# A change to a kernel

A Trainium2 kernel in raw Bass. Each change is traced through the code before it is run; then its result is given, and at the end why.

## The inputs

From the reference program:

~~~python
kernel_name = 'mk_flamingo_gated_d2_seqx_r8_4fc3f5'
~~~

The reference program's inputs, by name, type and shape:

~~~text
x: float32 [16, 128, 128]
ctx_1024: float32 [16, 120, 128]
g_xattn: float32 [2]
g_ffn: float32 [2]
L0_xattn_Wq: float32 [128, 128]
L0_xattn_bq: float32 [128]
L0_xattn_Wk: float32 [128, 128]
L0_xattn_bk: float32 [128]
L0_xattn_Wv: float32 [128, 128]
L0_xattn_bv: float32 [128]
L0_xattn_Wo: float32 [128, 128]
L0_xattn_bo: float32 [128]
L0_ffn_norm_scale: float32 [128]
L0_ffn_wg: float32 [128, 16]
L0_ffn_bg: float32 [16]
L0_ffn_w1: float32 [16, 128, 256]
L0_ffn_b1: float32 [16, 256]
L0_ffn_w2: float32 [16, 128, 128]
L0_ffn_b2: float32 [16, 128]
L1_xattn_Wq: float32 [128, 128]
L1_xattn_bq: float32 [128]
L1_xattn_Wk: float32 [128, 128]
L1_xattn_bk: float32 [128]
L1_xattn_Wv: float32 [128, 128]
L1_xattn_bv: float32 [128]
L1_ffn_W_exp: float32 [128, 512]
L1_ffn_b_exp: float32 [512]
L1_ffn_up_weights: float32 [9, 256, 2, 2]
L1_ffn_up_bias: float32 [512]
L1_ffn_down_weights: float32 [9, 256, 2, 2]
L1_ffn_W_con: float32 [512, 128]
L1_ffn_b_con: float32 [128]
L1_ffn_down_bias: float32 [128]
~~~

## The kernel

This version passes the check below. Parts that the changes do not touch are left out, as marked.

~~~python
from contextlib import ExitStack
import numpy as np
import concourse.bass as bass
from concourse import mybir
F32 = mybir.dt.float32
F32R = mybir.dt.float32r
ALU = mybir.AluOpType
ACT = mybir.ActivationFunctionType
AX = mybir.AxisListType
P = 128
GB = 4
LIMIT = 7.0
ALPHA = 1.702
EPS = 1e-5
GELU_LIMIT = float(LIMIT / (1.0 + np.exp(-ALPHA * LIMIT)))
class Own:
    def __init__(self, eng, sem):
        self.eng, self.sem, self.n, self.base = eng, sem, 0, 0
    def then_wait(self, ins):
        ins.then_inc(self.sem, 1)
        self.n += 1
        self.eng.wait_ge(self.sem, self.base + self.n)
    def mark(self, ins):
        ins.then_inc(self.sem, 1)
        self.n += 1
    def wait(self):
        self.eng.wait_ge(self.sem, self.base + self.n)
def flamingo_layers(nc, a, out):
    NT, NB, D = a["x"].shape
    M = a["ctx_1024"].shape[2]
    E = a["L0_ffn_wg"].shape[1]
    HD = 8
    H = D // HD
    HG = 4
    HR = H // HG
    G = NB // GB
    GT = GB * NT
    HID = a["L1_ffn_W_exp"].shape[1]
    STAGES = a["flies"].shape[0] // 2
# ... lines 40 to 45 stand in the diff
    with ExitStack() as ctx:
        def sb(name, shape, dt=F32):
            return ctx.enter_context(nc.sbuf_tensor(name, shape, dt))
        def sem(name):
            return ctx.enter_context(nc.semaphore(name))
        x_sb = sb("x_sb", [P, NB, D])
        xr = sb("xr", [P, NB, D])
        v_all = sb("v_all", [M, NB, 2 * D])
        v1_all = v_all[:, :, D:2 * D]
# ... lines 55 to 59 left out
        stats = sb("stats", [P, NB, 6])
        mean = sb("mean", [P, NB])
        rr = sb("rr", [P, 2, NB])
        rstd, rms = rr[:, 0, :], rr[:, 1, :]
        warm = sb("warm", [P, 2])
        rings = sb("rings", [P, 7, 2, GT])
        ident = sb("ident", [P, P])
# ... lines 67 to 72 left out
        rows = sb("rows", [P, 5 * D + 4 + E])
# ... lines 74 to 81 left out
        tg = sb("tg", [P, 4])
# ... lines 83 to 86 left out
        xn = sb("xn", [P, GB, D])
        xnt = sb("xnt", [P, GT])
        kt_row = sb("kt_row", [P, G, GB * M])
        qt_row = sb("qt_row", [P, 2, GT])
# ... lines 91 to 130 left out
        cs = sb("cs", [P, 5, 2, NB])
        minus_half = sb("minus_half", [P, 1])
        bw = sb("bw", [P, 2, 2 * HID])
# ... lines 134 to 136 left out
        ubs = sb("ubs", [HC, 3, P])
        ubx = sb("ubx", [P, 3, HC])
        ubw = sb("ubw", [HC, (STAGES - 2) * 2 * P])
# ... lines 140 to 146 stand in the diff
        OF = (2, 3, 0, 1)
        def score_bank(b, n):
            return bank[(HG * b + n) % 3]
        def turned_bank(b, gg):
            return bank[3 + (HG * b + gg) % 3]
        names = """ld_x0 ld_x1 ld_x2 ld_x3 ld_wa ld_wb ld_kb ld_small ld_w2 ld_moe ld_ffn ld_ub ctx_ld0 ctx_ld1 ctx_ld2 ctx_ld3 id_rdy consts qs_zero which_rdy ks_fill pick_rdy
            tanh_rdy xr_rdy xn_rdy xn_turned bvb_rdy bo_mm v1_rdy xnt_rdy
            k0_mm kt_rdy k1_mm k1_rdy v_mm v_rdy q_mm qt_rdy ks_ld0 ks_ld1 qs_ld0 qs_ld1
            s_mm nt_rdy nt_turned mxr_rdy mx_ld0 mx_ld1 bo_rdy st_mm exp_rdy v_st pv_mm ot_rdy ot_turned on_rdy on_turned ont_rdy o_mm x1_rdy
# ... lines 156 to 164 stand in the diff
        def pipelined(eng, body):
            for g in range(G):
                body(g)
        def first(g):
            return isinstance(g, int) and g == 0
        def last(g):
            return isinstance(g, int) and g == G - 1
        def high(g):
            return xhl[:, :, :].rearrange("p s c -> p (s c)")[:, bass.ds((g % 2) * 2 * GT, GT)]
        def low(g):
            return xhl[:, :, :].rearrange("p s c -> p (s c)")[:, bass.ds((g % 2) * 2 * GT + GT, GT)]
        block = ctx.enter_context(nc.Block())
        @block.sync
        def _(sp):
# ... lines 179 to 181 left out
            sp.dma_start(wt[:, 0:4, :], a["weights"][:, 0:4, :]).then_inc(s["ld_wa"], 16)
            rows_in(0)
            sp.dma_start(wt[:, 4:NW, :], a["weights"][:, 4:NW, :]).then_inc(s["ld_wb"], 16)
# ... lines 185 to 189 left out
            sp.dma_start(ubs[:, 0, :], a["L1_ffn_b_exp"]).then_inc(s["ld_ub"], 16)
            sp.dma_start(ubw[:, :], a["flies_chunks"]).then_inc(s["ld_ub"], 16)
# ... lines 192 to 204 left out
            sp.wait_ge(s["ks_fill"], 1)
            sp.wait_ge(s["kt_rdy"], 1)
            stack_k(0)
            sp.dma_start(wdn[:, :, :].rearrange("p c d -> p (c d)"), a["L1_ffn_W_con"]).then_inc(s["ld_ffn"], 16)
            sp.dma_start(bfly[:, 0, :], a["L1_ffn_W_exp"]).then_inc(s["ld_ffn"], 16)
            sp.dma_start(wg_sb[:, :], a["L0_ffn_wg"]).then_inc(s["ld_moe"], 16)
            sp.dma_start(b2_sb[:, :], a["L0_ffn_b2"]).then_inc(s["ld_moe"], 16)
            sp.wait_ge(s["qs_zero"], 1)
            sp.wait_ge(s["qt_rdy"], 1)
            stack_q(0)
            sp.wait_ge(s["kt_rdy"], 2)
            stack_k(1)
            sp.wait_ge(s["qt_rdy"], 2)
            stack_q(1)
            def stack_max(b):
                sp.wait_ge(s["mxr_rdy"], b + 1)
                sp.dma_start(qs[HD:P:32, (b // GB) % 2, :, b % GB * P:(b % GB + 1) * P], mxr[:, b % 2, :]
                             ).then_inc(s[f"mx_ld{b % 2}"], 16)
            for b in range(NB):
                stack_max(b)
                g = b // GB + 1
                if b == 2:
                    sp.wait_ge(s["xr_rdy"], G)
                    sp.dma_start(w2_sb[:, :, :], a["L0_ffn_w2"]).then_inc(s["ld_w2"], 16)
                if b % GB == 0 and 2 <= g < G:
                    sp.wait_ge(s["kt_rdy"], g + 1)
                    sp.wait_ge(s["st_mm"], (g - 1) * GB * HG)
                    stack_k(g)
# ... lines 233 to 243 stand in the diff
            own.mark(pool.memset(minus_half[:, :], -0.5))
            own.then_wait(pool.memset(ident[:, :], 0.0))
            pool.affine_select(out=ident[:, :], in_=ident[:, :], compare_op=ALU.not_equal, fill=1.0,
                               base=0, pattern=[[-1, P]], channel_multiplier=1).then_inc(s["id_rdy"], 1)
            own.mark(pool.memset(vst[:, :, :, :], 0.0))
            pool.memset(qs[:, :, :, :], 0.0).then_inc(s["qs_zero"], 1)
            own.wait()
# ... lines 251 to 255 left out
            def fetch(n):
                if n < NQ:
                    src = a["L0_ffn_w1"][:, 4 * n:4 * n + 4, :, :]
                    dst = bw[:, n % 2, :].rearrange("p (e t c) -> p e t c", e=4, t=2)
                elif n < NQ + 2 * STAGES:
                    v = a["flies"]
                    src = bass.AP(tensor=v.tensor, offset=v.offset + (n - NQ) * 2 * HID, ap=[[0, P], [1, 2 * HID]])
                    dst = bw[:, n % 2, :]
                else:
                    return
# ... lines 266 to 275 stand in the diff
                v = t[:, 0:width]
                return bass.AP(tensor=v.tensor, offset=v.offset + S,
                               ap=[v.ap[0], [2 * S, width // (2 * S)], [-S, 2], [1, S]])
# ... lines 279 to 282 left out
            def straight(dst, w, src):
                own.mark(pool.tensor_tensor(dst, w, src, ALU.mult))
            def crossed(dst, w, src, S, width):
                own.mark(pool.tensor_tensor(paired(dst, width, S), paired(w, width, S), swapped(src, width, S), ALU.mult))
            def summed(dst, a_, b_):
                own.wait()
                own.then_wait(pool.tensor_tensor(dst, a_, b_, ALU.add))
            inverse_root(1, GB, False)
            pool.wait_ge(s["ld_kb"], 16)
            pool.tensor_copy(bvb[:, :], bcol[:, CV0:CV0 + 1].to_broadcast([P, P])).then_inc(s["bvb_rdy"], 1)
# ... lines 293 to 295 left out
            pool.tensor_scalar(b1c[:, :], b1_in[:, 1, :], 1.0, None, ALU.add).then_inc(s["b1_rdy"], 1)
            for q in range(NQ):
# ... lines 298 to 301 left out
                ins = pool.tensor_tensor(lo, src, hi.bitcast(F32), ALU.subtract)
                ins.then_inc(s["w1_split"], 1)
# ... lines 304 to 306 left out
            for g in range(G):
                rows_ = slice(g * GB, (g + 1) * GB)
                pool.tensor_tensor(xr[:, rows_, :], x_sb[:, rows_, :],
                                   bcast[:, BO, :].unsqueeze(1).to_broadcast([P, GB, D]), ALU.add).then_inc(s["xr_rdy"], 1)
# ... lines 311 to 326 left out
                pool.tensor_tensor(upb[:, :], ubx[:, 0, :], up_bias, ALU.add).then_inc(s["upb_rdy"], 1)
            def values1(g):
                seqs = slice(g * GB, (g + 1) * GB)
                pool.wait_ge(s["v_rdy"], 2 * G)
                pool.tensor_tensor(v1_all[:, seqs, :], v1_all[:, seqs, :],
                                   bcast[0:M, BV1, :].unsqueeze(1).to_broadcast([M, GB, D]), ALU.add).then_inc(s["v1_rdy"], 1)
            pool.wait_ge(s["ld_ffn"], 16 * 2)
            def stage(k, op):
                n = NQ + k
                w, down = bw[:, n % 2, :], k >= STAGES
                S = 2 ** (2 * STAGES - 1 - k if down else k)
                if k == STAGES:
                    src = wdn[:, :, :].rearrange("p c d -> p (c d)")
                else:
                    src = bfly[:, (k - STAGES if down else k) % 2, :]
                dst = wup[:, :] if k == STAGES - 1 else bfly[:, ((k - STAGES if down else k) + 1) % 2, :]
                if op == 0:
                    fetched(n)
                    straight(bft[:, :], w[:, 0:HID], src)
                if op == 1:
                    crossed(bfx[:, :], w[:, HID:2 * HID], src, S, HID)
                if op == 2:
                    summed(dst, bft[:, :], bfx[:, :])
                    fetch(n + 2)
            for k in range(2 * STAGES - LATE):
                for op in range(3):
                    stage(k, op)
                if k == STAGES:
                    inverse_root(3, HALF, True)
            def remainders(g):
                pool.wait_ge(s["m_xh"], g + 1)
                pool.tensor_tensor(low(g), xnt[:, :], high(g).bitcast(F32), ALU.subtract).then_inc(s["m_xl"], 1)
            def product(g, e):
                n = g * E + e + 1
                pool.wait_ge(s["m_eq"], n)
# ... lines 362 to 389 stand in the diff
                act.dma_start(ctx_t[:, g, :].rearrange("p (b m) -> p b m", b=GB),
                              a["ctx_1024"][:, g * GB:(g + 1) * GB, :]).then_inc(s[f"ctx_ld{g}"], 16)
            context_in(0)
# ... lines 393 to 396 left out
            act.activation(warm[:, 0:1], minus_half[:, :], ACT.Exp)
            def keys(g):
                act.wait_ge(s["k0_mm"], g + 1)
                act.activation(kt_row[:, g, :], bank[4][:, 0:GB * M], ACT.Identity,
                               bias=bcol[:, CK0:CK0 + 1]).then_inc(s["kt_rdy"], 1)
                act.wait_ge(s["k1_mm"], g + 1)
                act.activation(k1_all[:, g * GB * M:(g + 1) * GB * M], bank[5][:, 0:GB * M], ACT.Identity,
                               bias=bcol[:, CK1:CK1 + 1]).then_inc(s["k1_rdy"], 1)
            def both_values(g):
                for half in range(2):
                    b = g * GB + 2 * half
                    act.wait_ge(s["v_mm"], 2 * g + half + 1)
                    act.activation(v_all[:, b:b + 2, :], bank[6 + half][0:M, :].rearrange("p (u d) -> p u d", u=2),
                                   ACT.Copy).then_inc(s["v_rdy"], 1)
            def rows_t(g):
# ... lines 412 to 414 left out
                act.activation(xnt[:, :], bank[3][:, :], ACT.Copy).then_inc(s["xnt_rdy"], 1)
            def queries(g):
                act.wait_ge(s["q_mm"], g + 1)
                act.activation(q_rows[g], bank[2][:, :], ACT.Identity,
                               bias=bcol[:, CQ0:CQ0 + 1]).then_inc(s["qt_rdy"], 1)
# ... lines 420 to 505 left out
            def attn1_xt(g):
                act.wait_ge(s["c_turned"], g + 1)
                act.activation(xct, TP[:, :], ACT.Copy).then_inc(s["c_xnt"], 1)
            def attn1_qt(g):
                act.wait_ge(s["c_q"], g + 1)
                act.activation(qt, TP[:, :], ACT.Identity, bias=bcol[:, CQ1:CQ1 + 1]).then_inc(s["c_qt"], 1)
# ... lines 512 to 516 left out
            def attn1_pt(g):
                act.wait_ge(s["c_p_turned"], g + 1)
                act.activation(p1t, TP[0:M, :], ACT.Copy).then_inc(s["c_pt"], 1)
            def turned_down():
                act.wait_ge(s["wd_turned"], 1)
                act.activation(wdn[:, :, :], TP[:, :].rearrange("p (c d) -> p c d", c=HC), ACT.Copy).then_inc(s["wd_rdy"], 1)
            def mixed(g):
                act.wait_ge(s["m_y"], g * E + E)
                act.activation(ys, SB[0][:, :], ACT.Copy).then_inc(s["m_ys"], 1)
            def mixture(g):
                for e in range(E):
                    n = g * E + e + 1
                    act.wait_ge(s["m_ha"], n)
                    need(act, "m_eq", n - 2)
                    act.activation(esg[:, e % 2, :], SB[1 + e % 2][:, :], ACT.Gelu_apprx_sigmoid,
                                   bias=b1_in[:, 0, e:e + 1]).then_inc(s["m_sg"], 1)
                    act.wait_ge(s["m_hb"], n)
                    need(act, "m_ec", n - 2)
                    act.activation(eb[:, e % 2, :], (SB[3], PK)[e % 2][:, :], ACT.Identity,
                                   bias=b1c[:, e:e + 1]).then_inc(s["m_eb"], 1)
                    if e == LAG - 1 and not first(g):
                        mixed(g - 1)
# ... lines 539 to 545 stand in the diff
                    if e == CQ_AT and not first(g):
                        attn1_qt(g - 1)
                    if e == EXP_AT and not last(g):
                        router_exp(g + 1)
                    if e == EXP_AT and not first(g):
                        attn1_exp(g - 1)
                    if e == CP_AT and not first(g):
# ... lines 553 to 582 stand in the diff
            def keys(g):
                pe.wait_ge(s[f"ctx_ld{g}"], 16)
                if g >= 1:
# ... lines 586 to 590 left out
            def both_values(g):
                for half in range(2):
                    if g >= 1:
                        pe.wait_ge(s["v_rdy"], 2 * g - 1 + half)
                    for u in (2 * half, 2 * half + 1):
                        mm = pe.matmul(bank[6 + half][0:M, (u % 2) * 2 * D:(u % 2 + 1) * 2 * D],
                                       ctx_t[:, g, u * M:(u + 1) * M],
                                       wt[:, WV0:WV0 + 2, :].rearrange("p i c -> p (i c)"), start=True, stop=True)
                    mm.then_inc(s["v_mm"], 1)
            def turn_rows0(g):
# ... lines 601 to 603 left out
                for u in range(GB):
                    mm = pe.transpose(bank[3][:, u * P:(u + 1) * P], xn_all[:, g * GB + u, :], ident[:, :])
                mm.then_inc(s["xn_turned"], 1)
            def queries(g):
# ... lines 608 to 610 left out
                pe.matmul(bank[2][:, :], wt[:, WQ0, :], xnt[:, :], start=True, stop=True).then_inc(s["q_mm"], 1)
# ... lines 612 to 627 left out
            def phase(b, half):
# ... lines 629 to 639 left out
                for r in range(HR):
                    for j in range(2):
                        if 0 <= b < NB:
                            gg = 2 * half + j
                            mm = pe.matmul(turned_bank(b, gg)[0:M, r * P:(r + 1) * P], ks[32 * gg:32 * gg + 32, i, r, mc],
# ... lines 645 to 647 left out
                        if ahead < NB:
                            n = 2 * half + j
                            rows32 = slice(32 * OF[n], 32 * OF[n] + 32)
                            mm = pe.matmul(score_bank(ahead, n)[:, r * M:(r + 1) * M], qs[rows32, ia, r, ta],
# ... lines 652 to 658 left out
            def values(b):
# ... lines 660 to 662 left out
                for half in range(2):
                    for odd in range(2):
                        for j in range(4):
                            h = half * 8 + 2 * j + odd
                            mm = pe.matmul(PO[32 * j:32 * j + 32, half * P:(half + 1) * P], vst[:, b % 2, h, :],
                                           prob[b % 2][:, h % HG, (h // HG) * P:(h // HG + 1) * P],
                                           start=(odd == 0), stop=(odd == 1))
                mm.then_inc(s["pv_mm"], 1)
            def turn_heads(b):
                pe.wait_ge(s["ot_rdy"], b + 1)
                for half in range(2):
                    mm = pe.transpose(PO[:, half * P:(1 + half) * P], ot[:, half * P:(half + 1) * P], ident[:, :])
                mm.then_inc(s["ot_turned"], 1)
            def turn_attn(b):
# ... lines 677 to 679 left out
                pe.transpose(TP[:, 0:P], on[:, :, :].rearrange("p h d -> p (h d)"), ident[:, :]).then_inc(s["on_turned"], 1)
            def project(b):
                pe.wait_ge(s["ont_rdy"], b + 1)
                pe.matmul(TP[:, 0:P], ont[:, :], wt[:, WO0, :], start=True, stop=True).then_inc(s["o_mm"], 1)
            def turn_normed(g):
# ... lines 685 to 688 left out
                for u in range(GB):
                    mm = pe.transpose((SB[0] if first(g) else TP)[:, u * P:(u + 1) * P], xn[:, u, :], ident[:, :])
                mm.then_inc(s["m_turned"], 1)
            def logits(g):
                pe.wait_ge(s["m_xnt"], g + 1)
                for u in range(GB):
                    mm = pe.matmul((SB[0] if first(g) else TP)[:, u * E:(u + 1) * E], xnt[:, u * P:(u + 1) * P], wg_sb[:, :],
                                   start=True, stop=True)
                mm.then_inc(s["m_lg_mm"], 1)
# ... lines 698 to 705 stand in the diff
            phase(-2, 0)
            queries(2)
            both_values(3)
# ... lines 709 to 751 left out
            def up(g, e):
                n = g * E + e + 1
                for branch, bk, read, done in ((0, HA[e % 2], "m_sg", "m_ha"), (1, HB_[e % 2], "m_eb", "m_hb")):
# ... lines 755 to 757 left out
                    pe.matmul(bk[:, :], w1_hi[:, e, branch, :], high(g), start=False, stop=True).then_inc(s[done], 1)
            def gate(g, e):
                need(pe, "m_eq", g * E + e - 1)
                pe.matmul(GBK[e % 2][:, :], pick_e[:, e, :], gt[:, :], start=True, stop=True).then_inc(s["m_gb"], 1)
            def down(g, e):
                if e == 0:
                    need(pe, "m_ys", g)
                    pe.matmul(Y[:, :], b2_sb[:, :], gt[:, :].bitcast(F32), start=True, stop=False,
                              skip_group_check=True)
                pe.wait_ge(s["m_s"], g * E + e + 1)
                pe.matmul(Y[:, :], w2_sb[:, e, :], es[e % len(es)], start=False, stop=(e == E - 1),
# ... lines 769 to 780 stand in the diff
            def attn1_turn(g):
                pe.wait_ge(s["c_xn"], g + 1)
                pe.wait_ge(s["m_x2"], g + 1)
                pe.wait_ge(s["m_lgd"], min(g + 3, G) if isinstance(g, int) else g + 3)
                for u in range(GB):
                    mm = pe.transpose(TP[:, u * P:(u + 1) * P], xc[:, u, :], ident[:, :])
                mm.then_inc(s["c_turned"], 1)
            def attn1_q(g):
                pe.wait_ge(s["c_xnt"], g + 1)
                pe.matmul(TP[:, :], wt[:, WQ1, :], xct, start=True, stop=True).then_inc(s["c_q"], 1)
            def attn1_scores(g):
                pe.wait_ge(s["c_qt"], g + 1)
                for u in range(GB):
                    mm = pe.matmul(TP[:, u * M:(u + 1) * M], qt[:, u * P:(u + 1) * P],
                                   k1_all[:, bass.ds((g * GB + u) * M, M)], start=True, stop=True)
                mm.then_inc(s["c_s"], 1)
            def attn1_p(g):
                pe.wait_ge(s["c_exp"], (g + 1) * GB)
                for u in range(GB):
                    mm = pe.transpose(TP[0:M, u * P:(u + 1) * P], p1[:, u, :], ident[:, :])
                mm.then_inc(s["c_p_turned"], 1)
            def attn1_values(g):
                pe.wait_ge(s["c_pt"], g + 1)
                pe.wait_ge(s["v1_rdy"], g + 1)
                for u in range(GB):
                    mm = pe.matmul(TP[:, u * P:(u + 1) * P], p1t[:, u * P:(u + 1) * P],
                                   v1_all[:, bass.ds(g * GB + u, 1), :], start=True, stop=True)
                mm.then_inc(s["c_pv"], 1)
            def mixture(g):
# ... lines 810 to 812 left out
                for e in range(E):
# ... lines 814 to 819 left out
                    if not first(g) or e >= 2:
                        up(g, e)
                    if e == 0:
                        pe.wait_ge(s["m_gt"], g + 1)
                    gate(g, e)
                    if e == LAG and not first(g):
                        turn_mixed(g - 1)
                    if e == XT_AT and not last(g):
# ... lines 828 to 834 stand in the diff
                    if e == CQ_AT and not first(g):
                        attn1_q(g - 1)
                    if e == CS_AT and not first(g):
                        attn1_scores(g - 1)
                    if e == CP_AT and not first(g):
                        attn1_p(g - 1)
                    if e == CV_AT and not first(g):
# ... lines 842 to 899 stand in the diff
            dve.wait_ge(s["id_rdy"], 1)
            own.then_wait(dve.tensor_reduce(which[:, :], ident[:, :].rearrange("p (g c) -> p c g", c=32), AX.X, ALU.add))
# ... lines 902 to 925 stand in the diff
                own.then_wait(dve.tensor_tensor(rstd_, root, sq, ALU.mult))
            def normed_rows(g):
                for u in range(GB):
                    b = g * GB + u
                    ins = dve.tensor_scalar(xn_all[:, b, :], x_sb[:, b, :], mean[:, b:b + 1], rstd[:, b:b + 1],
                                            ALU.subtract, ALU.mult)
                ins.then_inc(s["xn_rdy"], 1)
# ... lines 933 to 937 left out
            own.wait()
# ... lines 939 to 943 left out
            own.wait()
# ... lines 945 to 948 left out
            def row_bias():
                dve.wait_ge(s["ld_small"], 16)
                dve.wait_ge(s["tanh_rdy"], 1)
                own.then_wait(dve.tensor_scalar(bcast[:, BO, :], bcast[:, BO, :], tg[:, 0:1], None, ALU.mult))
                dve.wait_ge(s["bo_mm"], 1)
                dve.scalar_tensor_tensor(bcast[:, BO, :], bank[5][:, 0:P], tg[:, 0:1], bcast[:, BO, :],
                                         ALU.mult, ALU.add).then_inc(s["bo_rdy"], 1)
            def maxima(b, n):
                dve.wait_ge(s["s_mm"], b * HG + n + 1)
# ... lines 958 to 972 left out
            def norm_rows(g):
                for u in range(GB):
                    b = bass.ds(g * GB + u, 1)
                    ins = dve.tensor_scalar(xn[:, u, :], xr[:, b, :].rearrange("p o d -> p (o d)"),
# ... lines 977 to 987 left out
                dve.tensor_tensor(gw[:, 0, :, :], lg[:, :, :], best, ALU.subtract).then_inc(s["m_lgd"], 1)
# ... lines 989 to 1057 left out
            def rows_again(g):
                for u in range(GB):
                    b = bass.ds(g * GB + u, 1)
                    own.mark(dve.tensor_scalar(xo[:, u, :], xr[:, b, :].rearrange("p o d -> p (o d)"),
                                               mean[:, b], rstd[:, b], ALU.subtract, ALU.mult))
            def residual2(g):
# ... lines 1064 to 1067 left out
                rows = xr[:, bass.ts(g, GB), :]
# ... lines 1069 to 1076 left out
            def attn1_variances(g):
# ... lines 1078 to 1082 left out
                own.wait()
                variances(GB, cst, cmean[:, :])
            def attn1_norm(g, k):
                refined(k + 4, GB, crstd[:, :].unsqueeze(1))
                for u in range(GB):
                    b = bass.ds(g * GB + u, 1)
                    ins = dve.tensor_scalar(xc[:, u, :], xr[:, b, :].rearrange("p o d -> p (o d)"),
                                            cmean[:, u:u + 1], crstd[:, u:u + 1], ALU.subtract, ALU.mult)
                ins.then_inc(s["c_xn"], 1)
# ... lines 1092 to 1099 left out
            def attn1_residual(g):
                own.wait()
                dve.wait_ge(s["c_pv"], g + 1)
                for u in range(GB):
                    row = xr[:, bass.ds(g * GB + u, 1), :].rearrange("p o d -> p (o d)")
                    ins = dve.scalar_tensor_tensor(row, TP[:, u * P:(u + 1) * P], rs1[:, 1, u:u + 1], row,
                                                   ALU.mult, ALU.add)
                ins.then_inc(s["c_x3"], 1)
            def attn1_stats(g):
                dve.wait_ge(s["c_x3"], g + 1)
                dve.tensor_copy(gs[:, 3, 1:2], tg[:, 0:1])
                for u in range(GB):
# ... lines 1112 to 1117 stand in the diff
                    dve.wait_ge(s["m_sg"], n)
                    dve.wait_ge(s["m_gb"], n)
                    need(dve, "m_s", n - 2)
                    dve.scalar_tensor_tensor(eq[:, j, :], esg[:, j, :], GELU_LIMIT, (PQ, PO)[j][:, :],
                                             ALU.min, ALU.mult).then_inc(s["m_eq"], 1)
                    dve.wait_ge(s["m_eb"], n)
                    dve.tensor_scalar(ec[:, j, :], eb[:, j, :], LIMIT + 1.0, 1.0 - LIMIT, ALU.min, ALU.max
                                      ).then_inc(s["m_ec"], 1)
                    if not first(g):
                        if e == LAG - 1:
# ... lines 1128 to 1130 left out
                        if e == LAG + 1:
                            attn1_variances(g - 1)
                        if e == LAG + 3:
                            attn1_norm(g - 1, g)
                        if e == CS_AT:
                            attn1_maxima(g - 1)
                        if e == CP_AT:
                            attn1_sums(g - 1)
                        if e == CV_AT:
# ... lines 1140 to 1145 stand in the diff
                        if e == LAG:
                            norm_rows(g + 1)
                        if e == LG_AT:
                            router_top(g + 1)
                        if e == LG_AT + 1:
                            router_ties(g + 1)
                        if e == LG_AT + 4:
                            router_chosen(g + 1)
                        if e == LG_AT + 5:
                            router_gates(g + 1)
# ... lines 1156 to 1207 stand in the diff
    n = w.shape[1] * 2
    rows = []
    for k, m in enumerate(w):
        v = m.reshape(n // (2 << k), 1 << k, 2, 2)
        one, two = (v[..., 1, 0], v[..., 0, 1]) if transposed else (v[..., 0, 1], v[..., 1, 0])
        rows.append([np.stack([v[..., 0, 0], v[..., 1, 1]], axis=1).reshape(n),
                     np.stack([one, two], axis=1).reshape(n)])
    return np.array(rows)
def laid_out(v):
    up = coefficients(v["L1_ffn_up_weights"], False)
    down = coefficients(v["L1_ffn_down_weights"], True)
# ... lines 1219 to 1257 left out
~~~

## The check

Each version is built for the chip and then run in the instruction-level simulator with its race detector on. The run must end, and the outputs must be finite and agree with the reference within bounds. A version can fail by a data race, a semaphore race, a deadlock, NaN or inf, wrong values, a read of memory that it has not written, or a refusal by the build. The simulator fills memory that was never written with NaN and refuses most reads of bytes that still belong to an earlier tile.

## Change 1, to the kernel above

~~~diff
--- before.py
+++ after.py
@@ -40,6 +40,7 @@
     HC = HID // P
     LAG, XT_AT, LG_AT, CX_AT, CQ_AT, CS_AT, EXP_AT, CP_AT, CV_AT, GT_AT = 3, 6, 7, 8, 9, 10, 11, 12, 13, 15
     LATE = 4
+    NORM4 = 8
     HALF = NB // 2
     SCALE = HD ** -0.5
     assert NT == P and D == P and H == HG * HR
@@ -140,7 +141,11 @@
         wup = sb("wup", [P, HID])
         wdn = sb("wdn", [P, HC, D])
         upb = sb("upb", [P, HC])
-        gh = x_sb[:, :, :].rearrange("p (c b) d -> p c (b d)", c=HC)
+        kt_flat = kt_row[:, :, :].rearrange("p g t -> p (g t)")
+        xns = (xn, rings[:, 0, 1, :].rearrange("p (b d) -> p b d", b=GB))
+        xnts = (xnt[:, :], rings[:, 0, 0, :])
+        hid = ([bw[:, c // 2, c % 2 * GT:(c % 2 + 1) * GT] for c in range(HC)],
+               [qt_row[:, 0, :], qt_row[:, 1, :], kt_flat[:, 0:GT], kt_flat[:, GT:2 * GT]])
         bcd = sb("bcd", [P, D])
         bank = [ctx.enter_context(nc.psum_tensor(f"bank{i}", [P, 512], F32)) for i in range(8)]
         SB, PK, PQ, TP, PO = bank[0:4], bank[4], bank[5], bank[6], bank[7]
@@ -156,9 +161,10 @@
             w1_split b1_rdy
             m_xn m_turned m_xnt m_xh m_xl m_lg_mm m_lgd m_exp m_ghl m_g_turned m_gt m_ha m_hb m_gb m_sg m_eb m_eq
             m_ec m_s m_y m_ys m_ys_turned m_x2 c_xn c_turned c_xnt c_q c_qt c_s c_max c_exp c_p_turned c_pt c_pv c_x3
-            ln2_var ln2_pow d_xn d_turned d_xnt d_h d_g d_o d_x4 d_out dve_own pool_own bw_ld0 bw_ld1
+            ln2_var ln2_pow d_xn d_bias d_turned d_xnt d_h d_g d_o d_x4 d_out dve_own pool_own bw_ld0 bw_ld1
             bf_rdy wd_turned wd_rdy us_rdy ub_turned ub_rdy upb_rdy""".split()
         s = {n: sem(n) for n in names}
+        CH = (SB[1], SB[3], PQ, SB[2], PO)
         def need(eng, name, value):
             if not isinstance(value, int) or value > 0:
                 eng.wait_ge(s[name], value)
@@ -233,11 +239,11 @@
                 if b % GB == 1 and 2 <= g < G:
                     sp.wait_ge(s["qt_rdy"], g + 1)
                     stack_q(g)
-            for g in range(G):
+            for g in range(G + 1):
+                seqs = slice(g * GB, (g + 1) * GB) if g < G - 1 else slice((g + G - 1) * 2, (g + G) * 2)
                 sp.wait_ge(s["d_x4"], g + 1)
-                sp.dma_start(out[:, g * GB:(g + 1) * GB, :],
-                             xr[:, g * GB:(g + 1) * GB, :]).then_inc(s["d_out"], 16)
-            sp.wait_ge(s["d_out"], 16 * G)
+                sp.dma_start(out[:, seqs, :], xr[:, seqs, :]).then_inc(s["d_out"], 16)
+            sp.wait_ge(s["d_out"], 16 * (G + 1))
         @block.gpsimd
         def _(pool):
             own = Own(pool, s["pool_own"])
@@ -266,10 +272,10 @@
                 pool.dma_start(dst, src).then_inc(s[f"bw_ld{n % 2}"], 16)
             def fetched(n):
                 pool.wait_ge(s[f"bw_ld{n % 2}"], 16 * (n // 2 + 1))
-            def inverse_root(k, n, both):
+            def inverse_root(k, n, both, at=0):
                 pool.wait_ge(s["ln2_var"], k)
                 j = 2 if both else 1
-                pool.tensor_tensor(cs[:, 1, 0:j, 0:n], cs[:, 0, 0:j, 0:n],
+                pool.tensor_tensor(cs[:, 1, 0:j, at:at + n], cs[:, 0, 0:j, at:at + n],
                                    minus_half[:, 0:1].unsqueeze(2).to_broadcast([P, j, n]), ALU.pow
                                    ).then_inc(s["ln2_pow"], 1)
             def swapped(t, width, S):
@@ -362,28 +368,40 @@
                 pool.wait_ge(s["m_ec"], n)
                 need(pool, "m_y", n - len(es))
                 pool.tensor_tensor(es[e % len(es)], eq[:, e % 2, :], ec[:, e % 2, :], ALU.mult).then_inc(s["m_s"], 1)
+            def with_biases(g):
+                pool.wait_ge(s["d_xn"], g + 1)
+                rows_ = xr[:, g * GB:(g + 1) * GB, :]
+                pool.tensor_tensor(rows_, rows_, bcd[:, :].unsqueeze(1).to_broadcast([P, GB, D]), ALU.add
+                                   ).then_inc(s["d_bias"], 1)
             def mixture(g):
                 for e in range(E):
                     product(g, e)
-                    if first(g) and e < 3 * LATE:
-                        stage(2 * STAGES - LATE + e // 3, e % 3)
-                    if first(g) and e == 3 * LATE:
+                    if g < G - 1 and e % HG == 1:
+                        i = g * HG + e // HG
+                        stage(2 * STAGES - LATE + i // 3, i % 3)
+                    if g == G - 2 and e == E - 2:
                         pool.tensor_copy(bft[0:1, 0:1], bfly[0:1, STAGES % 2, 0:1]).then_inc(s["bf_rdy"], 1)
                         pool.wait_ge(s["bf_rdy"], 1)
                         up_bias_stages()
-                    if first(g) and e >= 3 * LATE:
-                        values1(e - 3 * LATE)
+                    if first(g) and e >= E - G:
+                        values1(e - E + G)
                     if e == E - 2 and first(g):
                         inverse_root(4, HALF, True)
                     if e == LAG + 2 and not first(g):
                         inverse_root(g + 4, GB, False)
                     if e == XT_AT and not last(g):
                         remainders(g + 1)
+                    if e == NORM4 + 1 and last(g):
+                        inverse_root(G + 4, 2 * GB, False)
+                    if e >= E - 2 and last(g):
+                        with_biases(e - E + 2)
             remainders(0)
             pipelined(pool, mixture)
-            inverse_root(G + 4, 3 * GB, False)
-            inverse_root(G + 5, GB, False)
+            inverse_root(G + 5, GB, False, GB)
             inverse_root(G + 6, GB, False)
+            with_biases(2)
+            inverse_root(G + 7, GB, False)
+            with_biases(3)
         @block.scalar
         def _(act):
             def context_in(g):
@@ -539,7 +557,7 @@
                     if e == XT_AT and not last(g):
                         normed_t(g + 1)
                         high_t(g + 1)
-                    if e == E - 2 and first(g):
+                    if e == 1 and last(g):
                         turned_down()
                     if e == CX_AT and not first(g):
                         attn1_xt(g - 1)
@@ -553,30 +571,41 @@
                         attn1_pt(g - 1)
                     if e == E - 1 and not last(g):
                         gates_t(g + 1)
-            pipelined(act, mixture)
-            mixed(G - 1)
             def hidden_xt(g):
                 act.wait_ge(s["d_turned"], g + 1)
-                act.activation(xnt[:, :], PK[:, :], ACT.Copy).then_inc(s["d_xnt"], 1)
-            def hidden(g):
-                if g >= 1:
-                    act.wait_ge(s["d_o"], g)
-                for c in range(HC):
-                    act.wait_ge(s["d_h"], g * HC + c + 1)
-                    act.activation(gh[:, c, :], SB[c][:, :], ACT.Gelu, bias=upb[:, c:c + 1]).then_inc(s["d_g"], 1)
+                act.activation(xnts[g % 2], (TP if g == 0 else PK)[:, :], ACT.Copy).then_inc(s["d_xnt"], 1)
+            def hidden(g, c):
+                need(act, "d_o", g - 1)
+                act.wait_ge(s["d_h"], g * HC + c + 1)
+                act.activation(hid[g % 2][c], CH[(g * HC + c) % 5][:, :], ACT.Gelu, bias=upb[:, c:c + 1]).then_inc(s["d_g"], 1)
+            def hidden_half(c, i):
+                g, t = G - 1, slice(i * GT // 2, (i + 1) * GT // 2)
+                act.wait_ge(s["d_o"], g - 1)
+                act.wait_ge(s["d_h"], (g + i) * HC + c + 1)
+                act.activation(hid[g % 2][c][:, t], CH[((g + i) * HC + c) % 5][:, t], ACT.Gelu, bias=upb[:, c:c + 1]).then_inc(s["d_g"], 1)
+            pipelined(act, mixture)
             hidden_xt(0)
+            act.wait_ge(s["upb_rdy"], 1)
+            hidden(0, 0)
+            hidden(0, 1)
+            mixed(G - 1)
+            hidden(0, 2)
+            hidden_xt(1)
+            hidden(0, 3)
+            for c in range(HC):
+                hidden(1, c)
             attn1_xt(G - 1)
-            act.wait_ge(s["upb_rdy"], 1)
-            hidden(0)
+            hidden_xt(2)
             attn1_qt(G - 1)
-            hidden_xt(1)
+            act.activation(warm[:, 0:1], minus_half[:, :], ACT.Exp)
             attn1_exp(G - 1)
             attn1_pt(G - 1)
-            hidden(1)
-            hidden_xt(2)
-            hidden(2)
+            for c in range(HC):
+                hidden(2, c)
             hidden_xt(3)
-            hidden(3)
+            for i in range(2):
+                for c in range(HC):
+                    hidden_half(c, i)
         @block.tensor
         def _(pe):
             pe.wait_ge(s["id_rdy"], 1)
@@ -698,8 +727,6 @@
             def turn_gates(g):
                 pe.wait_ge(s["m_ghl"], g + 1)
                 need(pe, "c_x3", g - 1)
-                if g == 1:
-                    pe.wait_ge(s["wd_rdy"], 1)
                 for u in range(GB):
                     mm = pe.transpose((SB[0] if first(g) else TP)[0:2 * E, u * P:(u + 1) * P], ghl[:, u, :], ident[:, :])
                 mm.then_inc(s["m_g_turned"], 1)
@@ -769,12 +796,26 @@
                           skip_group_check=True).then_inc(s["m_y"], 1)
             def turn_mixed(g):
                 pe.wait_ge(s["m_ys"], g + 1)
+                if g == G - 2:
+                    pe.wait_ge(s["wd_rdy"], 1)
+                if last(g):
+                    pe.wait_ge(s["d_xnt"], 1)
                 for u in range(GB):
                     mm = pe.transpose(TP[:, u * P:(u + 1) * P], ys[:, u * P:(u + 1) * P], ident[:, :])
                 mm.then_inc(s["m_ys_turned"], 1)
+            def turn_rows(g):
+                pe.wait_ge(s["d_xn"], g + 1)
+                if g == 0:
+                    pe.wait_ge(s["c_x3"], G - 1)
+                if g >= 2:
+                    pe.wait_ge(s["d_xnt"], g)
+                for u in range(GB):
+                    mm = pe.transpose((TP if g == 0 else PK)[:, u * P:(u + 1) * P], xns[g % 2][:, u, :], ident[:, :])
+                mm.then_inc(s["d_turned"], 1)
             def turn_down():
                 pe.wait_ge(s["bf_rdy"], 1)
-                pe.wait_ge(s["m_lgd"], 2)
+                pe.wait_ge(s["m_gt"], G)
+                pe.wait_ge(s["c_x3"], G - 2)
                 for c in range(HC):
                     mm = pe.transpose(TP[:, c * P:(c + 1) * P], bfly[:, STAGES % 2, c * P:(c + 1) * P], ident[:, :])
                 mm.then_inc(s["wd_turned"], 1)
@@ -828,7 +869,7 @@
                         turn_normed(g + 1)
                     if e == LG_AT and not last(g):
                         logits(g + 1)
-                    if e == E - 2 and first(g):
+                    if e == 1 and last(g):
                         turn_down()
                     if e == CX_AT and not first(g):
                         attn1_turn(g - 1)
@@ -842,58 +883,71 @@
                         attn1_values(g - 1)
                     if e == GT_AT and not last(g):
                         turn_gates(g + 1)
+                    if e == E - 1 and last(g):
+                        turn_rows(0)
                     if e >= LAG:
                         down(g, e - LAG)
                     elif not first(g):
                         down(g - 1, E - LAG + e)
             pipelined(pe, mixture)
-            for e in range(E - LAG, E):
-                down(G - 1, e)
-            pe.wait_ge(s["c_x3"], G - 1)
+            def hidden_in(g, c):
+                pe.wait_ge(s["d_xnt"], g + 1)
+                need(pe, "d_g", g * HC + c - 4)
+                pe.matmul(CH[(g * HC + c) % 5][:, :], wup[:, c * P:(c + 1) * P], xnts[g % 2], start=True,
+                          stop=True).then_inc(s["d_h"], 1)
+            def hidden_half(c, i):
+                g, t = G - 1, slice(i * GT // 2, (i + 1) * GT // 2)
+                pe.wait_ge(s["d_xnt"], g + 1)
+                need(pe, "d_g", (g + i) * HC + c - 4)
+                pe.matmul(CH[((g + i) * HC + c) % 5][:, t], wup[:, c * P:(c + 1) * P], xnts[g % 2][:, t], start=True,
+                          stop=True).then_inc(s["d_h"], 1)
+            def hidden_out(g, us):
+                pe.wait_ge(s["d_g"], (g + 1) * HC + (HC if g == G - 1 and 3 in us else 0))
+                need(pe, "d_x4", g)
+                for u in us:
+                    for c in range(HC):
+                        mm = pe.matmul((TP if g == G - 1 and 3 in us else SB[0])[:, u * P:(u + 1) * P], hid[g % 2][c][:, u * P:(u + 1) * P], wdn[:, c, :],
+                                       start=(c == 0), stop=(c == HC - 1))
+                if 3 in us or g == G - 1:
+                    mm.then_inc(s["d_o"], 1)
+            every = range(GB)
+            pe.wait_ge(s["m_sg"], G * E - 1)
+            hidden_in(0, 0)
+            down(G - 1, E - 3)
+            pe.wait_ge(s["m_eb"], G * E - 1)
+            hidden_in(0, 1)
+            down(G - 1, E - 2)
+            pe.wait_ge(s["m_eq"], G * E - 1)
+            hidden_in(0, 2)
+            down(G - 1, E - 1)
+            pe.wait_ge(s["m_sg"], G * E)
+            hidden_in(0, 3)
+            pe.wait_ge(s["m_eb"], G * E)
+            turn_rows(1)
             turn_mixed(G - 1)
             pe.wait_ge(s["m_eq"], G * E)
-            def turn_rows(g):
-                pe.wait_ge(s["d_xn"], g + 1)
-                if g >= 1:
-                    pe.wait_ge(s["d_xnt"], g)
-                for u in range(GB):
-                    mm = pe.transpose(PK[:, u * P:(u + 1) * P], xn[:, u, :], ident[:, :])
-                mm.then_inc(s["d_turned"], 1)
-            def hidden_in(g):
-                pe.wait_ge(s["d_xnt"], g + 1)
+            for c in range(HC):
+                hidden_in(1, c)
+            pe.wait_ge(s["wd_rdy"], 1)
+            hidden_out(0, every)
+            attn1_turn(G - 1)
+            turn_rows(2)
+            attn1_q(G - 1)
+            hidden_out(1, every[:1])
+            attn1_scores(G - 1)
+            hidden_out(1, every[1:])
+            attn1_p(G - 1)
+            hidden_in(2, 0)
+            attn1_values(G - 1)
+            for c in range(1, HC):
+                hidden_in(2, c)
+            hidden_out(2, every)
+            turn_rows(3)
+            for i in range(2):
                 for c in range(HC):
-                    if g >= 1:
-                        pe.wait_ge(s["d_g"], (g - 1) * HC + c + 1)
-                    pe.matmul(SB[c][:, :], wup[:, c * P:(c + 1) * P], xnt[:, :], start=True,
-                              stop=True).then_inc(s["d_h"], 1)
-            def hidden_out(g):
-                pe.wait_ge(s["d_g"], (g + 1) * HC)
-                if g >= 1:
-                    pe.wait_ge(s["d_x4"], g)
-                else:
-                    pe.wait_ge(s["wd_rdy"], 1)
-                for u in range(GB):
-                    for c in range(HC):
-                        mm = pe.matmul(PO[:, u * P:(u + 1) * P], gh[:, c, u * P:(u + 1) * P], wdn[:, c, :],
-                                       start=(c == 0), stop=(c == HC - 1))
-                mm.then_inc(s["d_o"], 1)
-            turn_rows(0)
-            hidden_in(0)
-            attn1_turn(G - 1)
-            attn1_q(G - 1)
-            turn_rows(1)
-            attn1_scores(G - 1)
-            hidden_in(1)
-            attn1_p(G - 1)
-            attn1_values(G - 1)
-            hidden_out(0)
-            turn_rows(2)
-            hidden_in(2)
-            hidden_out(1)
-            turn_rows(3)
-            hidden_in(3)
-            hidden_out(2)
-            hidden_out(3)
+                    hidden_half(c, i)
+            hidden_out(3, every[:2])
+            hidden_out(3, every[2:])
         @block.vector
         def _(dve):
             own = Own(dve, s["dve_own"])
@@ -902,24 +956,25 @@
             dve.tensor_tensor(which2[:, :], which[0:32, 0:E], which[0:32, E:2 * E], ALU.add).then_inc(s["which_rdy"], 1)
             own.then_wait(dve.tensor_copy(ks[:, 0, :, :], which[:, HD:HD + 1].unsqueeze(2).to_broadcast([P, HR, GB * M])))
             dve.tensor_copy(ks[:, 1, :, :], ks[:, 0, :, :]).then_inc(s["ks_fill"], 1)
-            def variances(n, stat, mean_, both=False):
+            def variances(n, stat, mean_, both=False, at=0):
+                c = slice(at, at + n)
                 own.mark(dve.tensor_tensor(mean_, stat[:, :, 1], stat[:, :, 4], ALU.add))
-                own.mark(dve.tensor_tensor(cs[:, 2, 0, 0:n], stat[:, :, 1], stat[:, :, 4], ALU.subtract))
-                own.mark(dve.tensor_tensor(cs[:, 3, 0, 0:n], stat[:, :, 2], stat[:, :, 5], ALU.add))
+                own.mark(dve.tensor_tensor(cs[:, 2, 0, c], stat[:, :, 1], stat[:, :, 4], ALU.subtract))
+                own.mark(dve.tensor_tensor(cs[:, 3, 0, c], stat[:, :, 2], stat[:, :, 5], ALU.add))
                 own.wait()
                 own.mark(dve.tensor_scalar(mean_, mean_, 0.5, None, ALU.mult))
-                own.mark(dve.tensor_tensor(cs[:, 2, 0, 0:n], cs[:, 2, 0, 0:n], cs[:, 2, 0, 0:n], ALU.mult))
-                own.mark(dve.tensor_scalar(cs[:, 3, 0, 0:n], cs[:, 3, 0, 0:n], 1.0 / D, EPS, ALU.mult, ALU.add))
+                own.mark(dve.tensor_tensor(cs[:, 2, 0, c], cs[:, 2, 0, c], cs[:, 2, 0, c], ALU.mult))
+                own.mark(dve.tensor_scalar(cs[:, 3, 0, c], cs[:, 3, 0, c], 1.0 / D, EPS, ALU.mult, ALU.add))
                 own.wait()
-                ins = dve.scalar_tensor_tensor(cs[:, 0, 0, 0:n], cs[:, 2, 0, 0:n], 0.25, cs[:, 3, 0, 0:n],
+                ins = dve.scalar_tensor_tensor(cs[:, 0, 0, c], cs[:, 2, 0, c], 0.25, cs[:, 3, 0, c],
                                                ALU.mult, ALU.add)
                 if both:
                     own.then_wait(ins)
-                    ins = dve.tensor_scalar(cs[:, 0, 1, 0:n], cs[:, 0, 0, 0:n], 1.0 + EPS, -EPS, ALU.mult, ALU.add)
+                    ins = dve.tensor_scalar(cs[:, 0, 1, c], cs[:, 0, 0, c], 1.0 + EPS, -EPS, ALU.mult, ALU.add)
                 ins.then_inc(s["ln2_var"], 1)
-            def refined(k, n, rstd_, j=1):
+            def refined(k, n, rstd_, j=1, at=0):
                 dve.wait_ge(s["ln2_pow"], k)
-                root, sq, v = cs[:, 1, 0:j, 0:n], cs[:, 4, 0:j, 0:n], cs[:, 0, 0:j, 0:n]
+                root, sq, v = (cs[:, i, 0:j, at:at + n] for i in (1, 4, 0))
                 own.then_wait(dve.tensor_tensor(sq, root, root, ALU.mult))
                 own.then_wait(dve.tensor_tensor(sq, sq, v, ALU.mult))
                 own.then_wait(dve.tensor_scalar(sq, sq, -0.5, 1.5, ALU.mult, ALU.add))
@@ -1112,6 +1167,20 @@
                     b = bass.ds(g * GB + u, 1)
                     own.mark(dve.bn_stats(stats[:, b, :].rearrange("p o s -> p (o s)"),
                                           xr[:, b, :].rearrange("p o d -> p (o d)")))
+            def normed(g):
+                own.wait()
+                need(dve, "d_turned", g - 1)
+                for u in range(GB):
+                    b = g * GB + u
+                    ins = dve.tensor_scalar(xns[g % 2][:, u, :], xr[:, b, :], mean[:, b:b + 1], rstd[:, b:b + 1],
+                                            ALU.subtract, ALU.mult)
+                ins.then_inc(s["d_xn"], 1)
+            def residual4(g, us):
+                rows = xr[:, g * GB + us[0]:g * GB + us[-1] + 1, :]
+                dve.wait_ge(s["d_bias"], g + 1)
+                dve.wait_ge(s["d_o"], g + 1 + (1 if g == G - 1 and 3 in us else 0))
+                dve.scalar_tensor_tensor(rows, (TP if g == G - 1 and 3 in us else SB[0])[:, us[0] * P:(us[-1] + 1) * P].rearrange("p (b d) -> p b d", b=len(us)),
+                                         tg[:, 3:4], rows, ALU.mult, ALU.add).then_inc(s["d_x4"], 1)
             def mixture(g):
                 for e in range(E):
                     j, n = e % 2, g * E + e + 1
@@ -1140,6 +1209,17 @@
                             attn1_residual(g - 1)
                         if e == E - 1:
                             attn1_stats(g - 1)
+                    if last(g):
+                        if e == NORM4:
+                            own.wait()
+                            variances(2 * GB, stats[:, 0:2 * GB, :], mean[:, 0:2 * GB])
+                        if e == NORM4 + 3:
+                            refined(G + 4, 2 * GB, rr[:, 0:1, 0:2 * GB])
+                            normed(0)
+                        if e == NORM4 + 4:
+                            normed(1)
+                        if e == NORM4 + 6:
+                            rows_again(g)
                     if e == 1 and g == 1:
                         refined(4, HALF, rr[:, :, HALF:NB], 2)
                     if not last(g):
@@ -1156,52 +1236,27 @@
             mixture(0)
             for g in range(1, G):
                 mixture(g)
-            def normed(g):
-                own.wait()
-                if g >= 1:
-                    dve.wait_ge(s["d_turned"], g)
-                for u in range(GB):
-                    b = g * GB + u
-                    ins = dve.tensor_scalar(xn[:, u, :], xr[:, b, :], mean[:, b:b + 1], rstd[:, b:b + 1],
-                                            ALU.subtract, ALU.mult)
-                ins.then_inc(s["d_xn"], 1)
-            def with_biases(g):
-                dve.wait_ge(s["d_xn"], g + 1)
-                rows = xr[:, g * GB:(g + 1) * GB, :]
-                own.mark(dve.tensor_tensor(rows, rows, bcd[:, :].unsqueeze(1).to_broadcast([P, GB, D]), ALU.add))
-            def residual4(g):
-                rows = xr[:, g * GB:(g + 1) * GB, :]
-                own.wait()
-                dve.wait_ge(s["d_o"], g + 1)
-                dve.scalar_tensor_tensor(rows, PO[:, :].rearrange("p (b d) -> p b d", b=GB), tg[:, 3:4], rows,
-                                         ALU.mult, ALU.add).then_inc(s["d_x4"], 1)
-            done = 3 * GB
-            rows_again(G - 1)
+            two, three, every = 2 * GB, 3 * GB, range(GB)
             own.wait()
-            variances(done, stats[:, 0:done, :], mean[:, 0:done])
-            refined(G + 4, done, rr[:, 0:1, 0:done])
-            normed(0)
+            variances(GB, stats[:, two:three, :], mean[:, two:three], at=GB)
             residual2(G - 1)
             attn1_variances(G - 1)
-            attn1_norm(G - 1, G + 1)
-            normed(1)
-            with_biases(0)
+            refined(G + 5, GB, rr[:, 0:1, two:three], at=GB)
+            attn1_norm(G - 1, G + 2)
+            normed(2)
+            residual4(0, every)
             attn1_maxima(G - 1)
-            with_biases(1)
             attn1_sums(G - 1)
+            residual4(1, every)
             attn1_residual(G - 1)
-            residual4(0)
-            normed(2)
             attn1_stats(G - 1)
             own.wait()
-            variances(GB, stats[:, done:NB, :], mean[:, done:NB])
-            refined(G + 6, GB, rr[:, 0:1, done:NB])
+            variances(GB, stats[:, three:NB, :], mean[:, three:NB])
+            refined(G + 7, GB, rr[:, 0:1, three:NB])
             normed(3)
-            with_biases(2)
-            with_biases(3)
-            residual4(1)
-            residual4(2)
-            residual4(3)
+            residual4(2, every)
+            residual4(3, every[:2])
+            residual4(3, every[2:])
 def by_row_groups(v):
     return v.reshape((4, 4, 8) + v.shape[1:]).swapaxes(0, 1).swapaxes(1, 2).reshape(v.shape)
 def coefficients(w, transposed):
~~~

### Trace

1. The hunks in order.
- `NORM4 = 8` is added.
- `gh` goes. `xns`, `xnts` and `hid` become pairs over `xn`, `xnt`, `rings[:, 0]`, `bw`, `qt_row`, `kt_row`.
- Semaphore `d_bias` and the rotation `CH` = banks 1, 3, 5, 2, 7 are added.
- SP makes five stores.
- `inverse_root` gains `at`.
- Pool takes over `with_biases`. The late stages spread over g = 0..2, `bf_rdy` moves to g = 2, and the roots become G+4..G+7.
- ACT: `turned_down` moves to g = 3, e = 1, and the tail is new.
- PE: the `wd_rdy` wait moves to `turn_mixed`, `turn_down` gets new waits, `turn_rows(0)` writes TP, and the tail is new.
- DVE: `at` is added, `normed(0)` and `normed(1)` run inside `mixture(3)`, and `residual4` is split.

2. Constants. `hidden_out(3, ...)` and `ld_x0..3` give G = 4 and NB = 16. `values1(e - 3 * LATE)` over four groups gives E = 16. Also HC = 4 and GT = 512. The stage index `i = g * HG + e // HG` runs 0..11, which is LATE stages of three ops. The last one is at g = 2, e = 13, before `bf_rdy` at e = 14. The stores cover 0:4, 4:8, 8:12, 12:14, 14:16, and `d_x4` is raised five times.

3. Root counts. The roots of `mixture` reach 7 at g = 3, e = 5. G+4 = 8 matches the variance at e = 8, and the tail variances are 9 (`at=GB`), 10 and 11, matching G+5, G+6 and G+7. Root 10 reads columns 0:4, while root 9 uses 4:8. `attn1_variances(3)` writes `cs[:, 0, 0, 0:4]` after `refined(8, ...)` has waited on `ln2_pow` 8. `stats` rows 0:8 are written by `attn1_stats(1)` at g = 2, e = 15, and are covered by `own.wait()`. The numbering holds.

4. TP at the start of g = 3. `turn_down` waits `m_gt` 4 and `c_x3` 2, which cover the last ACT and DVE readers. `turn_mixed(2)` waits `wd_rdy`. Can Pool's `bf_rdy` form a cycle? It needs only product (2, 14). The waits inside `up_bias_stages` are left out. No cycle appears in the printed lines.

5. Does `xns[1]` or `xnts[1]` lie under a live buffer? `normed(1)` writes `rings[:, 0, 1]` at g = 3, e = 12, in the middle of the mixture. The lines that define `esg`, `eb`, `eq`, `ec`, `es`, `ys`, `xc` and `xo` are left out, so this cannot be settled.

6. `normed(0)` writes `xn`. Its last reader is `turn_normed(3)` at g = 2, e = 6. DVE's later wait on `m_gb` comes from a later PE matmul, and the Trainium skill, TensorE: Matmul & The Clock Gate, states that matmuls complete in program order. `hidden_xt(0)` writes `xnt`, which Pool's `remainders(3)` read. ACT's `need(act, "m_eq", ...)` follows DVE's `need(dve, "m_s", ...)`, and those products come after `remainders(3)` on Pool, which orders the overwrite.

7. `turn_rows(0)` into TP waits `c_x3` 3, raised by `attn1_residual(2)` at DVE e = 13. `turn_mixed(3)` waits `d_xnt` 1 before writing TP again.

8. `hidden_in(0, c)` writes banks 1, 3, 5, 2.
- Bank 1 is `SB[1 + e % 2]` for e = 14, covered by `m_sg` 63.
- Bank 3 is covered by `m_eb` 63.
- PQ is covered by `m_eq` 63.
- Bank 2 for e = 15 is covered by `m_sg` 64.
- PK for `turn_rows(1)` is covered by `m_eb` 64, and PO for index 4 by `m_eq` 64.

For rotation, index n reuses the bank of n−5, whose gelu makes `d_g` = n−4, exactly `need(pe, "d_g", g * HC + c - 4)`. The halves run indices 12..19 under the same rule, each in its own bank.

9. `hid[0]` is `bw`. Pool's last stage reads precede `upb_rdy`, since `up_bias_stages` follows them and ACT waits on it. Whether a late `fetch` is outstanding: the last `fetch(n + 2)` calls fall in the `return` branch, and earlier ones are consumed through `fetched`. `wup` is written before the mixture. `hid[1]` includes `qt_row` and `kt_row`. Is attn1's `qt` an alias of `qt_row`? `attn1_qt(3)` falls after `hidden(1, c)` and before most of `hidden_out(1)`, so an alias would corrupt it. The definition of `qt` is left out.

10. SB[0] as the output bank. `hidden_out(0)` must follow ACT's `mixed(3)`. PE's `turn_mixed(3)` waits `m_ys` 4 earlier. `hidden_out(g)` waits `d_x4` g. `hidden_out(1, every[:1])` raises nothing, and `every[1:]` raises `d_o` to 2. The total reaches 5, as `residual4(3, every[2:])` needs. TP for the last half needs `attn1_residual(3)` done. `need(pe, "d_x4", 3)` comes from `residual4(2)`, later on DVE, and `attn1_stats` waits `c_x3` 4 in between. The groups `start=(c == 0)` run one after another per u and do not interleave.

11. `hid` reuse. `hidden(2, c)` waits `d_o` 1 for `hid[0]`. `hidden_half` waits `d_o` 2 for `hid[1]`. The second half writes columns 256:512 while `hidden_out(3, every[:2])` reads 0:256, which are disjoint. That call waits `d_g` 16, and the next waits 20.

12. `xnts` reuse. `hidden_xt(2)` waits `d_turned` 3, raised by a PE transpose issued after every `hidden_in(0, c)`. `hidden_xt(3)` follows `hidden_in(1, c)` in the same way. `normed(2)` waits `d_turned` 1 and `normed(3)` waits 2. `turn_rows(3)` waits `d_xnt` 3 for PK.

13. `xr` rows. `with_biases(g)` waits `d_xn` g+1 and `residual4` waits `d_bias`. Rows 8:12 are normed after their stats and variance. `rows_again(3)` at e = 14 reads `mean` and `rstd` 12:16, which variance 8 does not touch. It writes `xo`, read by `residual2(2)` at e = 2 on the same engine, with `own` waits between. The tail variance writes `mean[:, 8:12]`, last read by `rows_again(2)` much earlier.

14. Deadlock in the tail.
- PE `hidden_in(0, 0)` needs `hidden_xt(0)`, which follows ACT's e = 15 and needs `turn_rows(0)`, issued at e = 15.
- Pool's `with_biases(0)` and `with_biases(1)` need `normed` at e = 11 and e = 12.
- `mixed(3)` needs `m_y` 64, and PE reaches `down(3, 15)` after `hidden_in(0, 2)`, which waits on no `d_g`.
- `attn1_turn(3)` needs `c_xn` 4, which DVE gives before any `residual4`. Its `m_lgd` wait is `min(6, 4)` = 4.
- `hidden_out(1)` needs `residual4(0)`, which DVE issues before `attn1_maxima(3)`.
- `attn1_p(3)` follows `hidden_out(1, every[1:])`, so `residual4(1)` is satisfied.
- `hidden_in(2, 0)` needs `d_g` 4 and `d_xnt` 3, both earlier on ACT.
- `hidden_in(2, 3)` needs `d_g` 7.

Every chain resolves.

15. Semaphore producers. `d_bias` has Pool only, `d_g` ACT only, `d_h` and `d_o` PE only, `d_x4` DVE only. `d_out` is awaited at its full 80. Pool's new operands are all SBUF. `warm` is written twice by ACT, with many waits on ACT-derived chains in between.

16. Weighing. No fault follows from the printed lines. The riskiest new access among them is the reuse of `CH` banks right after the mixture, closed by the `m_sg`, `m_eb` and `m_eq` waits and `need(pe, "d_g", g * HC + c - 4)`. The aliases of steps 5 and 9 remain undecided and would show as a race if live. The forecast is a pass.

Verdict before the run: it passes the check (chance of passing: 62 in 100).

### Result

The version passed the check. It also gave the right result on a Trainium2 chip.

## Why change 1 passed

A near version failed with a data race:

~~~text
PsumBankConflict: PSUM bank conflict (core 0): Activation READ(bank5) and the earlier PE WRITE(bank5) both use PSUM bank 5, partitions 0-31, and nothing orders them: the earlier instruction is PE instruction #1627 and engine Activation is only synchronized with PE instructions through #1623.
Prior Instruction I-3881 :  PE Matmult wait:S[d_g]>=8 out=[dt.float32@bank5_set+256:[[512, 128], [1, 256]]] in=[dt.float32@rings_set+256:[[7168, 128], [1, 256]], dt.float32@wup_set:[[512, 128], [1, 128]]] start_tensor_calc=True stop_tensor_calc=True tile_size=(128, 128) tile_position=(0, 0)  update:S[d_h]++1
[cut]
~~~

From that version to this one (the hunks that bear on the fault; one other is left out):

~~~diff
--- before.py
+++ after.py
@@ -583,5 +583,5 @@
                 act.wait_ge(s["d_o"], g - 1)
                 act.wait_ge(s["d_h"], (g + i) * HC + c + 1)
-                act.activation(hid[g % 2][c][:, t], CH[(g * HC + c) % 5][:, t], ACT.Gelu, bias=upb[:, c:c + 1]).then_inc(s["d_g"], 1)
+                act.activation(hid[g % 2][c][:, t], CH[((g + i) * HC + c) % 5][:, t], ACT.Gelu, bias=upb[:, c:c + 1]).then_inc(s["d_g"], 1)
             pipelined(act, mixture)
             hidden_xt(0)
@@ -899,14 +899,13 @@
                 g, t = G - 1, slice(i * GT // 2, (i + 1) * GT // 2)
                 pe.wait_ge(s["d_xnt"], g + 1)
-                need(pe, "d_g", g * HC + c - 4)
-                pe.matmul(CH[(g * HC + c) % 5][:, t], wup[:, c * P:(c + 1) * P], xnts[g % 2][:, t], start=True,
+                need(pe, "d_g", (g + i) * HC + c - 4)
+                pe.matmul(CH[((g + i) * HC + c) % 5][:, t], wup[:, c * P:(c + 1) * P], xnts[g % 2][:, t], start=True,
                           stop=True).then_inc(s["d_h"], 1)
             def hidden_out(g, us):
                 pe.wait_ge(s["d_g"], (g + 1) * HC + (HC if g == G - 1 and 3 in us else 0))
-                if us[0] == 0:
-                    need(pe, "d_x4", g)
+                need(pe, "d_x4", g)
                 for u in us:
                     for c in range(HC):
-                        mm = pe.matmul(SB[0][:, u * P:(u + 1) * P], hid[g % 2][c][:, u * P:(u + 1) * P], wdn[:, c, :],
+                        mm = pe.matmul((TP if g == G - 1 and 3 in us else SB[0])[:, u * P:(u + 1) * P], hid[g % 2][c][:, u * P:(u + 1) * P], wdn[:, c, :],
                                        start=(c == 0), stop=(c == HC - 1))
                 if 3 in us or g == G - 1:
~~~

The tightest place is the split last group. `hidden_half` writes only half a bank's columns, and the Trainium skill, PSUM — Partial Sum Buffer, states that two engines on one bank and quadrant collide even at different addresses. The message applies the same rule.

In the near version both halves used `CH[(g * HC + c) % 5]`. For g = 3, c = 0 that is index 12, `CH[2]` = PQ, bank 5, with wait `d_g` 12 − 4 = 8. This matches I-3881: `d_g` ≥ 8 and output `bank5_set+256`, the second half. The ACT reader is likely the first-half gelu of columns 0:256. Its latest wait on PE is `d_h` 13 (its `d_o` 2 comes from an earlier matmul), while the second-half matmul comes four matmuls later, which fits #1623 against #1627.

Here the index is `(g + i) * HC + c`. The second half runs 16..19, on banks 3, 5, 2, 7. Index 17 returns to bank 5 only after `need(pe, "d_g", (g + i) * HC + c - 4)` = 13, the gelu of index 12. Whole-bank `hidden_in` was protected by that same rule in both versions.

Sending the last output half to TP keeps it out of SB[0] while `residual4(3, every[:2])` reads that bank; the effect of this line alone was not run.

The trace in hindsight. Step 8 decided it: index n waits for the gelu of n − 5, halves included. It did not state that disjoint columns of one bank collide.

Step 8, "each in its own bank", is false: indices 12..19 take banks 5, 2, 7, 1, 3, 5, 2, 7, and three banks are reused under the `d_g` wait.

Step 3, "rows 0:8 are written by `attn1_stats(1)`", is false: it writes 4:8, and `attn1_stats(0)` writes 0:4 at g = 1.

Steps 4, 5 and 9 rested on left-out lines; step 13's "`residual2(2)` at e = 2" was a guess: it runs at e = `LAG` = 3. The race-free simulator run and the right chip result show that the aliases of steps 5 and 9 did no harm in these runs.

To carry over. When a matmul and its PSUM evacuation are split into column halves, list the bank and the wait value for each half. Check that no TensorE write shares a bank and quadrant with an unordered ScalarE or VectorE read, since disjoint columns do not protect it.
